# A change to a kernel

A Trainium2 kernel in raw Bass. Each change is traced through the code before it is run; then its result is given, and at the end why.

## The inputs

From the reference program:

~~~python
kernel_name = 'mk_macaron_d2_jaxref_r8_976b86'
~~~

The reference program's inputs, by name, type and shape:

~~~text
L0_attn_x: float32 [2, 1024, 128]
L0_attn_Wi: float32 [256, 128]
L0_attn_bi: float32 [128]
L0_attn_Wf: float32 [256, 128]
L0_attn_bf: float32 [128]
L0_attn_Wg: float32 [256, 128]
L0_attn_bg: float32 [128]
L0_attn_Wo: float32 [256, 128]
L0_attn_bo: float32 [128]
L0_attn_Weg: float32 [128, 128]
L0_attn_beg: float32 [128]
L0_attn_gamma: float32 [128]
L0_attn_beta: float32 [128]
L0_ffn_Wqkv: float32 [6, 128, 3072]
L0_ffn_q_scale: float32 [6, 64]
L0_ffn_k_scale: float32 [6, 64]
L0_ffn_Wo: float32 [6, 1024, 128]
L0_ffn_ln_g: float32 [6, 128]
L0_ffn_ln_b: float32 [6, 128]
L0_ffn_W1: float32 [6, 128, 682]
L0_ffn_b1: float32 [6, 682]
L0_ffn_W2: float32 [6, 341, 128]
L0_ffn_b2: float32 [6, 128]
L1_attn_weight_qkv: float32 [128, 384]
L1_attn_out_w: float32 [128, 128]
L1_attn_out_b: float32 [128]
L1_ffn_wg1: float32 [128, 32]
L1_ffn_bg1: float32 [32]
L1_ffn_wg2: float32 [32, 40]
L1_ffn_bg2: float32 [40]
L1_ffn_We: float32 [20, 128, 128]
L1_ffn_be: float32 [20, 128]
~~~

## The kernel

This version passes the check below. Parts that the changes do not touch are left out, as marked.

~~~python
from contextlib import ExitStack
import numpy as np
import concourse.bass as bass
from concourse import mybir
F32 = mybir.dt.float32
F16 = mybir.dt.float16
BF16 = mybir.dt.bfloat16
I32 = mybir.dt.int32
ALU = mybir.AluOpType
ACT = mybir.ActivationFunctionType
AX = mybir.AxisListType
P = 128
B, T = 2, 1024
NT = T // P
DEPTH, HEADS, DH, WIN = 6, 16, 64, 32
# ... lines 16 to 19 left out
INNER = HEADS * DH
FF = int(P * 4 * 2 / 3)
FFC = [(0, 128), (128, 128), (256, FF - 256)]
PAD = WIN + 1
# ... lines 24 to 27 left out
NEWTON = 12
NEG = -1e30
LV = 9
CH = 16
ROUND = 8 * CH
EXPERTS, TOPK, GH = 20, 2, 32
def rope_tables():
# ... lines 35 to 41 left out
    scale = (base[None, :] ** power[:, None]).astype(np.float32)
    scale = np.concatenate([scale, scale], -1)
# ... lines 44 to 54 left out
def rsqrt_steps(dve, done, at, v, y, t, least, add, between={}):
    k = 0
    def step(instruction):
        nonlocal k
        k += 1
        instruction.then_inc(done, 1)
        if k in between:
            between[k]()
        dve.wait_ge(done, at + k)
    step(dve.tensor_scalar(v, v, add, least, ALU.add, ALU.max))
    step(dve.tensor_scalar(y.bitcast(I32), v.bitcast(I32), 1, None, ALU.logical_shift_right))
    step(dve.tensor_scalar(y.bitcast(I32), y.bitcast(I32), -1.0, RSQRT_SEED, ALU.mult, ALU.add))
    for _ in range(3):
        step(dve.tensor_tensor(t, y, y, ALU.mult))
        step(dve.scalar_tensor_tensor(out=t, in0=t, scalar=-0.5, in1=v, op0=ALU.mult, op1=ALU.mult))
        step(dve.scalar_tensor_tensor(out=y, in0=t, scalar=1.5, in1=y, op0=ALU.add, op1=ALU.mult))
    assert k == NEWTON
# ... lines 72 to 84 left out
    def sb(name, shape, dt=F32):
        return ctx.enter_context(nc.sbuf_tensor(name, shape, dt))
# ... lines 87 to 89 left out
    def sem(name):
        if not held:
            ctx.callback(give_back)
        held.append(nc.alloc_semaphore(name=name))
        return held[-1]
# ... lines 95 to 98 left out
def load_phase(nc, c, d):
    with ExitStack() as ctx:
        sb, ps, sem = scope(nc, ctx)
        xt = sb("xt", [P, B * NT, P])
        rows = sb("rows", [P, P])
# ... lines 104 to 106 left out
        x_in, cleared, rows_in, mask_in, rest_in = sem("x_in"), sem("cleared"), sem("rows_in"), sem("mask_in"), sem("rest_in")
        ident_done, x_turned, rows_turned, copied, swapped = (
            sem("ident_done"), sem("x_turned"), sem("rows_turned"), sem("copied"), sem("swapped"))
        single = ["L0_attn_bi", "L0_attn_bf", "L0_attn_bo", "L0_attn_bg", "L0_attn_beg", "L0_attn_gamma", "L0_attn_beta", "L1_attn_out_b"]
        c.col = {name: DEPTH * LV + i for i, name in enumerate(single)}
        with nc.Block() as block:
            @block.gpsimd
            def _(pool):
                pool.memset(c.ident[:, :], 0.0).then_inc(ident_done, 1)
                pool.memset(rows[:, :], 0.0).then_inc(cleared, 1)
# ... lines 117 to 121 left out
                pool.tensor_copy(c.identb[:, :], c.ident[:, :]).then_inc(copied, 1)
                pool.memset(c.xA[:, :, 0:PAD], 0.0).then_inc(cleared, 1)
                pool.memset(c.xB[:, :, 0:PAD], 0.0).then_inc(cleared, 1)
                pool.memset(c.xA[:, :, PAD + T:], 0.0).then_inc(cleared, 1)
                pool.memset(c.ones[:, :], 1.0).then_inc(cleared, 1)
# ... lines 127 to 135 left out
            def _(act):
                act.wait_ge(cleared, 1)
                with nc.allow_non_contiguous_dma(reason="short vectors"):
# ... lines 139 to 141 left out
                    for name, row, s, w in layered:
                        act.dma_start(rows[row:DEPTH * LV:LV, 0:w], d[name][:, s:s + w]).then_inc(rows_in, 16)
# ... lines 144 to 151 left out
                for g in range(4):
                    b, t = g // 2, (g % 2) * 4
                    act.copy(c.X[:, b, PAD + t * P:PAD + (t + 4) * P], turned[g][:, :, :].rearrange("f t p -> f (t p)")).then_inc(copied, 1)
                act.wait_ge(rows_turned, 1)
                act.copy(c.cols[:, :], turned_rows[:, :]).then_inc(copied, 1)
            @block.vector
            def _(dve):
                dve.wait_ge(rest_in, 16 * 3)
                for i in range(2):
                    halves = [c.qks[:, j, :].rearrange("p (l a d) -> p l a d", a=2, d=DH // 2) for j in (i, 2 + i)]
                    for a in range(2):
                        dve.tensor_copy(halves[1][:, :, a, :], halves[0][:, :, 1 - a, :]).then_inc(swapped, 1)
            @block.tensor
            def _(pe):
# ... lines 166 to 172 left out
                pe.transpose(turned_rows[:, :], rows[:, :], c.ident[:, :]).then_inc(rows_turned, 1)
def norm_phase(nc, c, name, src, dst, affine=None):
    NGR = B * NG
    with ExitStack() as ctx:
        sb, ps, sem = scope(nc, ctx)
# ... lines 178 to 184 left out
        back = [ps(f"{name}back{g}", [P, 4 * P]) for g in range(NGR)]
        tok_ready, stat, aggr, var_ready, newton = sem(name + "tok_ready"), sem(name + "stat"), sem(name + "aggr"), sem(name + "var_ready"), sem(name + "newton")
        xn_ready, back_ready, out_done = sem(name + "xn_ready"), sem(name + "back_ready"), sem(name + "out_done")
        place = [(g // NG, PAD + (g % NG) * GT) for g in range(NGR)]
        with nc.Block() as block:
            @block.tensor
            def _(pe):
                for g, (b, s) in enumerate(place):
                    for j in range(4):
                        last = pe.transpose(tok[g][:, j, :], src[:, b, s + j * P:s + (j + 1) * P], c.ident[:, :])
                    last.then_inc(tok_ready, 1)
                for g in range(NGR):
                    pe.wait_ge(xn_ready, 4 * (g + 1))
                    for j in range(4):
                        last = pe.transpose(back[g][:, j * P:(j + 1) * P], xn[:, g, j, :], c.ident[:, :])
                    last.then_inc(back_ready, 1)
            @block.vector
            def _(dve):
                for g in range(NGR):
                    dve.wait_ge(tok_ready, g + 1)
                    for j in range(4):
                        dve.bn_stats(stats[:, g, j, :], tok[g][:, j, :]).then_inc(stat, 1)
# ... lines 207 to 213 left out
                rsqrt_steps(dve, newton, 0, var[:, :], rstd[:, :], tmp[:, :], 0.0, 1e-5)
# ... lines 215 to 219 left out
            def _(act):
                for g, (b, s) in enumerate(place):
                    act.wait_ge(back_ready, g + 1)
                    if affine:
                        gain, offset = (c.cols[:, c.col[x]:c.col[x] + 1] for x in affine)
                        act.activation(dst[:, b, s:s + GT], back[g][:, :], ACT.Identity, bias=offset, scale=gain).then_inc(out_done, 1)
                    else:
                        act.copy(dst[:, b, s:s + GT], back[g][:, :]).then_inc(out_done, 1)
def residual_phase(nc, c, name, scale):
    with ExitStack() as ctx:
        _, _, sem = scope(nc, ctx)
        done = sem(name)
        with nc.Block() as block:
            @block.vector
            def _(dve):
                for b in range(B):
                    dve.scalar_tensor_tensor(out=c.X[:, b, PAD:PAD + T], in0=c.xA[:, b, PAD:PAD + T], scalar=scale, in1=c.X[:, b, PAD:PAD + T],
                                             op0=ALU.mult, op1=ALU.add).then_inc(done, 1)
QUADS = HEADS // 4
TILES = B * NT
GROUP = 2
GCOLS = GROUP * P
GROUPS = TILES // GROUP
class TransformerSemaphores:
    def __init__(self, sem, nm):
# ... lines 245 to 248 left out
        self.table, self.cleared = sem(nm + "_table"), sem(nm + "_cleared")
# ... lines 250 to 252 left out
        self.q_ssq, self.k_ssq, self.newton = sem(nm + "_q_ssq"), sem(nm + "_k_ssq"), sem(nm + "_newton")
        self.q_sum, self.k_sum, self.q_scaled, self.k_scaled = (
            sem(nm + "_q_sum"), sem(nm + "_k_sum"), sem(nm + "_q_scaled"), sem(nm + "_k_scaled"))
        self.q_turned, self.k_turned, self.qt_ready, self.kt_ready, self.k_moved = (
# ... lines 257 to 259 left out
        self.summed = sem(nm + "_summed")
        self.inverted, self.p_scaled, self.p_turned, self.pt_ready = (
            sem(nm + "_inverted"), sem(nm + "_p_scaled"), sem(nm + "_p_turned"), sem(nm + "_pt_ready"))
        self.v_done, self.v_ready, self.pv_done = sem(nm + "_v_done"), sem(nm + "_v_ready"), sem(nm + "_pv_done")
# ... lines 264 to 271 stand in the diff
def tile_place(n):
    layer, rest = divmod(n, TILES)
    b, t = divmod(rest, NT)
    return layer, b, t
# ... lines 276 to 288 stand in the diff
        pe.wait_ge(s.xq_ready, 2 * n + 2)
        if n:
            pe.wait_ge(s.k_prod, 2 * n)
        for h in range(2):
            last = pe.matmul(qk[h], c.xq[n % 4][:, :], c.Wqk[layer % 2][:, h * 512:(h + 1) * 512], start=True, stop=True)
        last.then_inc(s.q_done, 1)
    def project_k(n):
        layer = tile_place(n)[0]
        pe.wait_ge(s.q_prod, 2 * n + 2)
        for h in range(2):
            last = pe.matmul(qk[h], c.xq[n % 4][:, :], c.Wqk[layer % 2][:, INNER + h * 512:INNER + (h + 1) * 512], start=True, stop=True)
        last.then_inc(s.k_done, 1)
    def turn_q(n):
        pe.wait_ge(s.q_scaled, n + 1)
        if n:
# ... lines 304 to 317 stand in the diff
        pe.wait_ge(s.kt_ready, 4 * n + 4)
        pe.wait_ge(s.k_moved, 2 * n + 2)
        for h in range(2):
            pe.matmul(sc[:, h * 512:(h + 1) * 512], c.identb[:, :], c.mask[:, t, :].unsqueeze(1).to_broadcast([P, 8, KEYS]),
                      start=True, stop=False, skip_group_check=True)
        for pair in range(PAIRS):
            for w in range(NW):
                last = pe.matmul(sc[WIN * w:WIN * w + WIN, pair * 2 * KEYS:(pair + 1) * 2 * KEYS],
# ... lines 326 to 329 left out
    def values(n, w):
        layer = tile_place(n)[0]
        pe.wait_ge(s.wvo_ready, 4 * (layer + 1))
        if w == 0 and n:
            pe.wait_ge(s.v_ready, 4 * n)
            before, j = divmod(n + 1, TILES)
            if before + 1 < N // TILES and 6 <= j < 8:
# ... lines 337 to 346 stand in the diff
        last.then_inc(s.v_done, 1)
# ... lines 348 to 354 stand in the diff
            last = pe.transpose(vp[:, quad * P:(quad + 1) * P], c.probs[n % 2][:, quad, pc, :, :].rearrange("p h j -> p (h j)"),
                                c.ident[:, :])
        last.then_inc(s.p_turned, 1)
    def attend(n):
        pe.wait_ge(s.v_ready, 4 * n + 4)
        pe.wait_ge(s.pt_ready, 2 * n + 2)
        if n:
            pe.wait_ge(s.x_done, n)
        first = NW * (n % 2)
        for pc in range(2):
            for quad in range(QUADS):
                for w in range(NW):
                    slot = (first + w - 1 + pc) % (2 * NW)
                    last = pe.matmul(o[WIN * w:WIN * w + WIN, 0:P], c.PT[:, pc, quad * P + WIN * w:quad * P + WIN * w + WIN],
                                     c.Vw[:, slot, quad * P:(quad + 1) * P],
                                     start=(pc == 0 and quad == 0), stop=(pc == 1 and quad == QUADS - 1), skip_group_check=True)
        last.then_inc(s.pv_done, 1)
    def turn_output(n):
        pe.wait_ge(s.o_ready, n + 1)
        pe.transpose(o[:, P:2 * P], c.at[:, :], c.ident[:, :]).then_inc(s.o_turned, 1)
    def turn_weights(layer, half):
# ... lines 376 to 380 left out
        for k in range(HALF):
            pair = half * HALF + k
            last = pe.transpose(vp[:, k * P:(k + 1) * P], c.Wv[:, pair * P:(pair + 1) * P], c.ident[:, :])
        last.then_inc(s.wv_turned, 1)
    def join_weights(layer, hq):
# ... lines 386 to 389 left out
        rows = slice(64 * par, 64 * par + 64)
        for quad in range(QUADS):
            pair = 2 * quad + hq // 2
            last = pe.matmul(vp[:, quad * P:(quad + 1) * P], c.WvT[rows, pair, :], c.Wo[rows, pair, :], start=True, stop=True)
        last.then_inc(s.wvo_done, 1)
# ... lines 395 to 476 stand in the diff
                turn_weights(layer + 1, j - 6)
            else:
                join_weights(layer + 1, j - 8)
def vector_program(dve, c, s, N):
# ... lines 481 to 487 stand in the diff
        return a.rearrange("p (h a d) -> p h a d", a=2, d=DH // 2)[:, :, ::-1, :]
    def rotate(i, n, prod):
# ... lines 490 to 526 stand in the diff
        dve.wait_ge(s.max_done, n + 1)
        if n >= 2:
            dve.wait_ge(s.p_turned, 2 * (n - 1))
        for pc in range(2):
            dve.tensor_tensor(c.probs[n % 2][:, :, pc, :, :],
                              sc.rearrange("p (q h a j) -> p q h a j", h=4, a=2, j=WIN)[:, :, :, pc, :],
                              c.mx[:, :].rearrange("p (q h) -> p q h", h=4).unsqueeze(3).to_broadcast([P, QUADS, 4, WIN]),
                              ALU.subtract).then_inc(s.centred, 1)
    def row_sums(n):
        dve.wait_ge(s.exp_done, n + 1)
        if n >= 2:
            dve.wait_ge(s.inverted, n - 1)
        dve.tensor_reduce(c.rsum[n % 2][:, :].rearrange("p (q h) -> p q h", h=4),
                          c.probs[n % 2][:, :, :, :, :].rearrange("p q a h j -> p q h a j"), AX.XY, ALU.add).then_inc(s.summed, 1)
    def invert(n):
        dve.wait_ge(s.summed, n + 1)
        if n >= 2:
            dve.wait_ge(s.p_scaled, 2 * (n - 1))
        dve.reciprocal(c.rinv[n % 2][:, :], c.rsum[n % 2][:, :]).then_inc(s.inverted, 1)
    def residual(n):
        layer, b, t = tile_place(n)
        at = PAD + t * P
        dve.wait_ge(s.o_turned, n + 1)
# ... lines 550 to 570 stand in the diff
        dve.wait_ge(s.f_lin, g + 1)
# ... lines 572 to 578 stand in the diff
    def finish(g):
        layer, b, at = group_place(g)
        k = layer * LV + 2
# ... lines 582 to 614 stand in the diff
    fa, fb = bank[:, 3072:3584], bank[:, 3584:4096]
    def square_q(n):
        act.wait_ge(s.q_done, n + 1)
        if n:
            act.wait_ge(s.q_ssq, n)
        act.activation(c.sq[:, 0:INNER], qk, ACT.Square).then_inc(s.q_sq, 1)
    def square_k(n):
        act.wait_ge(s.k_done, n + 1)
        if n:
            act.wait_ge(s.k_ssq, n)
        act.activation(c.sq[:, INNER:], qk, ACT.Square).then_inc(s.k_sq, 1)
    def take_q(n):
        if n:
            act.wait_ge(s.scored, n)
        for half in range(2):
            act.wait_ge(s.q_turned, 2 * n + half + 1)
            act.copy(c.QT[:, half * HALF:(half + 1) * HALF, :],
                     sc[:, half * 512:(half + 1) * 512].rearrange("p (k m) -> p k m", m=P)).then_inc(s.qt_ready, 1)
    def take_k(n):
        act.wait_ge(s.k_moved, 2 * n + 2)
        for half in range(2):
            act.wait_ge(s.k_turned, 2 * n + half + 1)
            for par in range(2):
                rows = slice(64 * par, 64 * par + 64)
                act.copy(c.KT[n % 2][rows, half * HALF:(half + 1) * HALF, par, WIN:],
                         sc[rows, half * 512:(half + 1) * 512].rearrange("p (k m) -> p k m", m=P)).then_inc(s.kt_ready, 1)
    def exponent(n):
        act.wait_ge(s.centred, 2 * n + 2)
        pr = c.probs[n % 2][:, :, :, :, :].rearrange("p q a h j -> p (q a h j)")
        act.activation(pr, pr, ACT.Exp).then_inc(s.exp_done, 1)
    def take_values(n, w):
        act.wait_ge(s.v_done, 4 * n + w + 1)
        if n:
            act.wait_ge(s.pv_done, n)
        act.copy(c.Vw[:, NW * (n % 2) + w, :], vp).then_inc(s.v_ready, 1)
    def take_probs(n, pc):
        act.wait_ge(s.p_turned, 2 * n + pc + 1)
        if n:
            act.wait_ge(s.pv_done, n)
        act.copy(c.PT[:, pc, :], vp).then_inc(s.pt_ready, 1)
    def take_output(n):
        act.wait_ge(s.pv_done, n + 1)
        if n:
            act.wait_ge(s.o_turned, n)
        act.copy(c.at[:, :], o[:, 0:P]).then_inc(s.o_ready, 1)
# ... lines 660 to 669 left out
    def scale(g):
        layer = group_place(g)[0]
        act.wait_ge(s.f_flipped, g + 1)
# ... lines 673 to 730 stand in the diff
        if layer >= 2:
            pool.wait_ge(s.k_prod, 2 * TILES * (layer - 1))
        scale = c.qks[:, 2 * (i % 2) + i // 2, layer * DH:(layer + 1) * DH]
        pool.tensor_tensor(c.rl[layer % 2][:, i, :].rearrange("p (t d) -> p t d", d=DH), c.rope[:, i, :, :],
                           scale.unsqueeze(1).to_broadcast([P, NT, DH]), ALU.mult).then_inc(s.table, 1)
    def shift(n):
        layer, b, t = tile_place(n)
        at = PAD + t * P
        if layer:
            pool.wait_ge(s.f_x, GROUPS * (layer - 1) + (n % TILES) // GROUP + 1)
        if n >= 4:
            pool.wait_ge(s.v_done, 4 * (n - 3))
        pool.tensor_copy(c.xq[n % 4][0:64, :], c.xA[0:64, b, at:at + P]).then_inc(s.xq_ready, 1)
        pool.wait_ge(s.xq_ready, 2 * n + 1)
        pool.tensor_copy(c.xq[n % 4][64:P, :], c.xA[64:P, b, at - 1:at - 1 + P]).then_inc(s.xq_ready, 1)
        pool.wait_ge(s.xq_ready, 2 * n + 2)
    def move_k(n):
        if n:
            pool.wait_ge(s.kt_ready, 4 * n)
        if n >= 2:
            pool.wait_ge(s.scored, n - 1)
        for par in range(2):
            rows = slice(64 * par, 64 * par + 64)
            if n % NT == 0:
                pool.memset(c.KT[n % 2][rows, :, par, 0:WIN], 0.0).then_inc(s.k_moved, 1)
            else:
                pool.tensor_copy(c.KT[n % 2][rows, :, par, 0:WIN], c.KT[1 - n % 2][rows, :, par, P:]).then_inc(s.k_moved, 1)
# ... lines 758 to 775 stand in the diff
        for pc in range(2):
            pr = c.probs[n % 2][:, :, pc, :, :]
            pool.tensor_tensor(pr, pr, c.rinv[n % 2][:, :].rearrange("p (q h) -> p q h", h=4).unsqueeze(3).to_broadcast([P, QUADS, 4, WIN]),
                               ALU.mult).then_inc(s.p_scaled, 1)
    def shift_rows(g):
        layer, b, at = group_place(g)
        pool.wait_ge(s.x_done, GROUP * (g + 1))
        if g:
            pool.wait_ge(s.f_rows, g)
        at += PAD
        pool.tensor_copy(c.fx[0:64, :], c.xB[0:64, b, at:at + GCOLS]).then_inc(s.fx_ready, 1)
        pool.wait_ge(s.fx_ready, 2 * g + 1)
        pool.tensor_copy(c.fx[64:P, :], c.xB[64:P, b, at - 1:at - 1 + GCOLS]).then_inc(s.fx_ready, 1)
        pool.wait_ge(s.fx_ready, 2 * g + 2)
# ... lines 790 to 818 stand in the diff
    for layer in range(N // TILES):
        if layer >= 2:
            sp.wait_ge(s.k_done, TILES * (layer - 1))
        sp.dma_start(c.Wqk[layer % 2][:, :], c.d["L0_ffn_Wqkv"][layer, :, 0:2 * INNER]).then_inc(s.weights_in[layer % 2], 16)
        if layer:
            sp.wait_ge(s.wvo_done, 4 * layer)
        sp.dma_start(c.Wv[:, :], c.d["L0_ffn_Wqkv"][layer, :, 2 * INNER:]).then_inc(s.stage_in, 16)
# ... lines 826 to 828 left out
        w1, w2 = c.W1[layer % 2], c.W2[layer % 2]
# ... lines 830 to 837 left out
def transformer(nc, c, nm):
    norm_phase(nc, c, nm + "n", c.X, c.xA)
    with ExitStack() as ctx:
        sb, ps, sem = scope(nc, ctx)
        c.rl = [sb(f"rl{i}" + nm, [P, 4, NT * DH]) for i in range(2)]
        c.Wqk = [sb(f"Wqk{i}" + nm, [P, 2 * INNER]) for i in range(2)]
        c.Wvo = [sb(f"Wvo{i}" + nm, [P, 4, QUADS * P]) for i in range(2)]
        c.Wv, c.Wo, c.WvT = sb("Wv" + nm, [P, INNER]), sb("Wo" + nm, [P, PAIRS, P]), sb("WvT" + nm, [P, PAIRS, P])
# ... lines 846 to 853 stand in the diff
        c.KT = [sb(f"KT{i}" + nm, [P, PAIRS, 2, WIN + P]) for i in range(2)]
        c.Vw = sb("Vw" + nm, [P, 2 * NW, QUADS * P])
        c.probs = [sb(f"probs{i}" + nm, [P, QUADS, 2, 4, WIN]) for i in range(2)]
        c.PT = sb("PT" + nm, [P, 2, QUADS * P])
        c.at = sb("at" + nm, [P, P])
        c.fx, c.fxnT = sb("fx" + nm, [P, GCOLS]), sb("fxnT" + nm, [P, GCOLS])
# ... lines 860 to 866 stand in the diff
        with nc.Block() as block:
            @block.sync
            def _(sp):
# ... lines 870 to 887 left out
def recurrence_phase(nc, c):
    with ExitStack() as ctx:
        sb, ps, sem = scope(nc, ctx)
# ... lines 891 to 893 left out
        bias = sb("gate_bias", [1, 5, P])
# ... lines 895 to 905 left out
        w_in, zeroed, w_split, table_loaded = sem("r_w_in"), sem("r_zeroed"), sem("r_w_split"), sem("r_table_loaded")
# ... lines 907 to 911 left out
        with nc.Block() as block:
            @block.sync
            def _(sp):
                for i, g in enumerate(GATES):
                    sp.dma_start(Wg[:, i, :, :], c.d[f"L0_attn_W{g}"].rearrange("(a p) n -> p a n", p=P)).then_inc(w_in, 16)
                    sp.dma_start(bias[:, i, :], c.d[f"L0_attn_b{g}"].rearrange("(a n) -> a n", a=1)).then_inc(w_in, 16)
                sp.dma_start(bias[:, 4, :], c.d["L0_attn_beg"].rearrange("(a n) -> a n", a=1)).then_inc(w_in, 16)
# ... lines 919 to 936 left out
        def tensor_steps(pe, it, first_round):
            def project(j, at, which):
                gate, part = which // 2, which % 2
# ... lines 940 to 986 left out
        with nc.Block() as block:
# ... lines 988 to 991 left out
            def _(act):
                act.activation(c.scrap[:, :], c.ones[:, 0:1], ACT.Exp).then_inc(table_loaded, 1)
        with nc.Fori(0, T // ROUND) as it:
            with nc.Block() as block:
# ... lines 996 to 999 left out
                def _(act):
                    for n in range(ROUND):
# ... lines 1002 to 1006 left out
                        act.activation(es[:, :, :].rearrange("p g b -> p (g b)"), s_bank[j][:, s * 2 * B:(s + 1) * 2 * B],
                                       ACT.Exp, scale=-1.0).then_inc(es_ready, 1)
                        act.wait_ge(o_done, n + 1)
                        act.activation(eo[:, :], o_bank[j][:, s * B:(s + 1) * B], ACT.Exp, scale=-1.0).then_inc(eo_ready, 1)
# ... lines 1011 to 1013 left out
                        act.activation(ex[:, :], e_bank[j][:, s * B:(s + 1) * B], ACT.Exp).then_inc(ex_ready, 1)
                @block.vector
                def _(dve):
                    for n in range(ROUND):
# ... lines 1018 to 1022 left out
                        dve.tensor_scalar(sg[:, :, :], es[:, :, :], 1.0, None, ALU.add).then_inc(sg_done, 1)
# ... lines 1024 to 1060 left out
                def _(pool):
                    for k in range(ROUND // CH):
                        pool.wait_ge(h_ready, (k + 1) * CH)
                        at = it * ROUND + (PAD + k * CH)
# ... lines 1065 to 1069 left out
def experts_phase(nc, c, nm):
    E, N16 = EXPERTS, B * NT
    EP = E + 8 - TOPK
    with ExitStack() as ctx:
        sb, ps, sem = scope(nc, ctx)
# ... lines 1075 to 1077 left out
        lg, pb, gates = sb("lg" + nm, [P, N16, E]), sb("pb" + nm, [P, N16, EP]), sb("gates" + nm, [P, N16, EP])
# ... lines 1079 to 1084 left out
        with ExitStack() as low:
# ... lines 1086 to 1088 left out
            w_in, small_in, h_done, gelu, logits = (sem(nm + x) for x in ("w_in", "small_in", "h_done", "gelu", "logits"))
# ... lines 1090 to 1163 left out
        with ExitStack() as low:
# ... lines 1165 to 1170 left out
            with nc.Block() as block:
# ... lines 1172 to 1205 left out
                def _(dve):
                    def add(b, t, n):
                        dve.wait_ge(turned, n + 1)
                        at = PAD + t * P
                        dve.scalar_tensor_tensor(out=c.X[:, b, bass.ds(at, P)], in0=o_ps[:, 0:P], scalar=0.5,
                                                 in1=c.X[:, b, bass.ds(at, P)], op0=ALU.mult, op1=ALU.add).then_inc(added, 1)
                    def body(b, t, n, before):
                        dve.tensor_copy(gates_now[b][:, :], gates[:, bass.ds(b * NT + t, 1), 0:E].rearrange("p n e -> p (n e)")).then_inc(gates_taken, 1)
                        dve.wait_ge(gates_taken, n + 1)
                        for e in range(E):
# ... lines 1216 to 1219 left out
                            gate, z, acc = gates_now[b][:, e:e + 1], z_ps[:, e * P:(e + 1) * P], y[b][e % 2][:, :]
# ... lines 1221 to 1226 left out
def full_attention_phase(nc, c):
    BAND = P // 4
    with ExitStack() as ctx:
        sb, ps, sem = scope(nc, ctx)
# ... lines 1231 to 1240 left out
        part = lambda i, n=1: bank[:, i * 512:(i + n) * 512]
        w_in, rounded, made, evacuated, turned_w = sem("fa_w_in"), sem("fa_rounded"), sem("fa_made"), sem("fa_evacuated"), sem("fa_turned_w")
        with nc.Block() as block:
# ... lines 1244 to 1248 left out
            def _(dve):
# ... lines 1250 to 1254 left out
                for lo in (0, P - BAND):
                    rows = slice(lo, lo + BAND)
# ... lines 1257 to 1259 left out
            def _(pe):
# ... lines 1261 to 1265 left out
                for n in range(B * NT):
                    if n % 4 == 0:
                        pe.wait_ge(evacuated, n // 4 + 1)
                    at = PAD + (n % NT) * P
# ... lines 1270 to 1276 left out
            def _(act):
                for what in range(2):
                    for g in range(4):
                        act.wait_ge(made, 4 * what + g + 1)
                        act.activation((qT, kT)[what][:, g // 2, (g % 2) * GT:(g % 2 + 1) * GT], part(4 * what + g), ACT.Copy,
                                       scale=(float(P) ** -0.5, 1.0)[what]).then_inc(evacuated, 1)
# ... lines 1283 to 1288 left out
        inverted, normed, p_turned, pt_ready = sem("fa_inverted"), sem("fa_normed"), sem("fa_p_turned"), sem("fa_pt_ready")
# ... lines 1290 to 1292 left out
        with nc.Block() as block:
# ... lines 1294 to 1308 left out
            def _(pe):
# ... lines 1310 to 1323 left out
                def attend(b, t, n):
                    pe.wait_ge(pt_ready, n + 1 + 1)
                    pe.wait_ge(y_ready, n + 1)
                    for k in range(NT):
                        last = pe.matmul(y_ps[:, 0:P], V[:, b * NT + k, :], pT[b][:, k * P:(k + 1) * P], start=(k == 0), stop=(k == NT - 1))
                    last.then_inc(y_done, 1)
# ... lines 1330 to 1344 left out
            def _(dve):
# ... lines 1346 to 1350 left out
                def rest(t, more):
# ... lines 1352 to 1357 left out
                    for b in range(B):
# ... lines 1359 to 1362 left out
                        at = t * P + PAD
                        bias = c.cols[:, c.col["L1_attn_out_b"]:c.col["L1_attn_out_b"] + 1]
# ... lines 1365 to 1368 left out
            def _(act):
                act.activation(c.scrap[:, :], c.ones[:, 0:1], ACT.Exp).then_inc(turned_w, 1)
                def exponent(b, t, n):
                    act.wait_ge(negated, n + 1)
                    if not is_zero(t):
                        act.wait_ge(p_turned, n)
                    act.activation(pr[b][:, :], s_ps[b], ACT.Exp, bias=mx[b][:, 0:1], accum_out=sm[b][:, 0:1]).then_inc(exped, 1)
# ... lines 1376 to 1388 left out
        sb, ps, sem = scope(nc, ctx)
# ... lines 1390 to 1417 left out
        sb, ps, sem = scope(nc, ctx)
# ... lines 1419 to 1423 left out
        c.X, c.xA, c.xB = (sb(x, [P, B, PAD + T + CH]) for x in ("X", "xA", "xB"))
        c.ident, c.identb = sb("ident", [P, P]), sb("identb", [P, P], BF16)
        c.ones, c.scrap = sb("ones", [P, P]), sb("scrap", [P, 1])
        c.cols = sb("cols", [P, P])
# ... lines 1428 to 1468 left out
~~~

## The check

Each version is built for the chip and then run in the instruction-level simulator with its race detector on. The run must end, and the outputs must be finite and agree with the reference within bounds. A version can fail by a data race, a semaphore race, a deadlock, NaN or inf, wrong values, a read of memory that it has not written, or a refusal by the build. The simulator fills memory that was never written with NaN and refuses most reads of bytes that still belong to an earlier tile.

## Change 1, to the kernel above

~~~diff
--- before.py
+++ after.py
@@ -264,8 +264,8 @@
         self.o_ready, self.o_turned, self.x_done = sem(nm + "_o_ready"), sem(nm + "_o_turned"), sem(nm + "_x_done")
         self.fx_ready, self.f_rows, self.f_stat, self.f_aggr = (
             sem(nm + "_fx_ready"), sem(nm + "_f_rows"), sem(nm + "_f_stat"), sem(nm + "_f_aggr"))
-        self.f_var, self.f_newton, self.f_xn, self.f_flipped = (
-            sem(nm + "_f_var"), sem(nm + "_f_newton"), sem(nm + "_f_xn"), sem(nm + "_f_flipped"))
+        self.f_var, self.table_loaded, self.f_xn, self.f_flipped = (
+            sem(nm + "_f_var"), sem(nm + "_table_loaded"), sem(nm + "_f_xn"), sem(nm + "_f_flipped"))
         self.f_xnT, self.f_gate, self.f_gelu, self.f_lin = (
             sem(nm + "_f_xnT"), sem(nm + "_f_gate"), sem(nm + "_f_gelu"), sem(nm + "_f_lin"))
         self.f_prod, self.f_out, self.f_x = sem(nm + "_f_prod"), sem(nm + "_f_out"), sem(nm + "_f_x")
@@ -276,13 +276,14 @@
 def group_place(g):
     layer, b, t = tile_place(GROUP * g)
     return layer, b, t * P
+def norm_runs(n, N):
+    return NEWTON * (n if n < N else N + (n - N) // 2)
 def tensor_program(pe, c, s, N):
     bank = c.bank
     qk = [bank[:, h * 512:(h + 1) * 512] for h in range(2)]
     vp, o = bank[:, 1024:1536], bank[:, 1536:2048]
     sc = bank[:, 2048:3072]
     fa, fb = bank[:, 3072:3584], bank[:, 3584:4096]
-    t1 = c.t1
     def project_q(n):
         layer = tile_place(n)[0]
         pe.wait_ge(s.weights_in[layer % 2], 16 * (layer // 2 + 1))
@@ -304,14 +305,14 @@
             pe.wait_ge(s.centred, 2 * n)
         for half in range(2):
             for k in range(half * HALF, (half + 1) * HALF):
-                last = pe.transpose(sc[:, k * P:(k + 1) * P], t1[:, k * P:(k + 1) * P], c.ident[:, :])
+                last = pe.transpose(sc[:, k * P:(k + 1) * P], c.t1[n % 2][:, k * P:(k + 1) * P], c.ident[:, :])
             last.then_inc(s.q_turned, 1)
     def turn_k(n):
         pe.wait_ge(s.k_scaled, n + 1)
         for half in range(2):
             pe.wait_ge(s.qt_ready, 2 * n + half + 1)
             for k in range(half * HALF, (half + 1) * HALF):
-                last = pe.transpose(sc[:, k * P:(k + 1) * P], t1[:, INNER + k * P:INNER + (k + 1) * P], c.ident[:, :])
+                last = pe.transpose(sc[:, k * P:(k + 1) * P], c.t1[n % 2][:, INNER + k * P:INNER + (k + 1) * P], c.ident[:, :])
             last.then_inc(s.k_turned, 1)
     def score(n):
         layer, b, t = tile_place(n)
@@ -337,10 +338,10 @@
                 pe.wait_ge(s.wv_ready, 2 * (before + 1) + j - 5)
             if before + 1 < N // TILES and 8 <= j < 12:
                 pe.wait_ge(s.wvo_ready, 4 * (before + 1) + j - 7)
-        if w == 1 or w == 3:
+        if w == 1:
+            pe.wait_ge(s.pt_ready, 2 * n + 2)
+        if w >= 2:
             pe.wait_ge(s.v_ready, 4 * n + w)
-        if w == 2:
-            pe.wait_ge(s.pt_ready, 2 * n + 2)
         for hq in range(4):
             last = pe.matmul(vp[WIN * hq:WIN * hq + WIN, :], c.xq[n % 4][:, WIN * w:WIN * w + WIN], c.Wvo[layer % 2][:, hq, :],
                              start=True, stop=True)
@@ -348,7 +349,7 @@
     def turn_probs(n, pc):
         pe.wait_ge(s.p_scaled, 2 * n + pc + 1)
         if pc == 0:
-            pe.wait_ge(s.v_ready, 4 * n + 2)
+            pe.wait_ge(s.v_ready, 4 * n + 1)
         else:
             pe.wait_ge(s.pt_ready, 2 * n + 1)
         for quad in range(QUADS):
@@ -395,82 +396,82 @@
     def rows(g):
         pe.wait_ge(s.fx_ready, 2 * g + 2)
         if g:
-            pe.wait_ge(s.f_x, g)
+            pe.wait_ge(s.f_prod, 3 * g)
         for j in range(GROUP):
-            last = pe.transpose(fa[:, j * P:(j + 1) * P], c.fx[:, j * P:(j + 1) * P], c.ident[:, :])
+            last = pe.transpose(fb[:, j * P:(j + 1) * P], c.fx[:, j * P:(j + 1) * P], c.ident[:, :])
         last.then_inc(s.f_rows, 1)
     def back(g):
         pe.wait_ge(s.f_xn, GROUP * (g + 1))
+        if g:
+            pe.wait_ge(s.f_x, g)
         for j in range(GROUP):
-            last = pe.transpose(fa[:, GCOLS + j * P:GCOLS + (j + 1) * P], c.fxn[:, j, :], c.ident[:, :])
+            last = pe.transpose(fa[:, j * P:(j + 1) * P], c.fxn[:, j, :], c.ident[:, :])
         last.then_inc(s.f_flipped, 1)
     def gates(g):
         layer = group_place(g)[0]
         pe.wait_ge(s.expand_in[layer % 2], 48 * (layer // 2 + 1))
         pe.wait_ge(s.f_xnT, g + 1)
-        if g:
-            pe.wait_ge(s.f_prod, 3 * g)
         for i, (at, w) in enumerate(FFC):
-            out = (fb[0:w, 0:GCOLS], fb[0:w, GCOLS:], fa[0:w, 0:GCOLS])[i]
+            out = (fb[0:w, 0:GCOLS], fb[0:w, GCOLS:], fa[0:w, GCOLS:])[i]
             last = pe.matmul(out, c.W1[layer % 2][:, FF + at:FF + at + w], c.fxnT[:, :], start=True, stop=True)
         last.then_inc(s.f_gate, 1)
     def lins(g):
         layer = group_place(g)[0]
         pe.wait_ge(s.f_gelu, 3 * g + 3)
         for i, (at, w) in enumerate(FFC):
-            out = (fb[0:w, 0:GCOLS], fb[0:w, GCOLS:], fa[0:w, GCOLS:])[i]
+            out = (fb[0:w, 0:GCOLS], fb[0:w, GCOLS:], fa[0:w, 0:GCOLS])[i]
             last = pe.matmul(out, c.W1[layer % 2][:, at:at + w], c.fxnT[:, :], start=True, stop=True)
         last.then_inc(s.f_lin, 1)
     def contract(g):
         layer = group_place(g)[0]
         pe.wait_ge(s.f_prod, 3 * g + 3)
         for i, (at, w) in enumerate(FFC):
-            last = pe.matmul(fa[:, 0:GCOLS], c.W2[layer % 2][0:w, i, :], c.fh[0:w, i, :], start=(i == 0), stop=(i == 2))
+            last = pe.matmul(fa[:, GCOLS:], c.W2[layer % 2][0:w, i, :], c.fh[0:w, i, :], start=(i == 0), stop=(i == 2))
         last.then_inc(s.f_out, 1)
     for half in range(2):
         turn_weights(0, half)
     for hq in range(4):
         join_weights(0, hq)
     G = N // GROUP
-    for i in range(N + 6):
+    for i in range(N + 7):
         new, now, old, last = i, i - 1, i - 2, i - 3
         even, g = i % 2 == 0, (i - 4) // 2
         layer, j = divmod(i, TILES)
         if new < N:
             project_q(new)
+        if 0 <= old < N:
+            values(old, 0)
+        if 0 <= last < N:
+            turn_output(last)
+        if not even and 0 <= g < G:
+            gates(g)
+        if 0 <= old < N:
+            turn_probs(old, 0)
+        if new < N:
+            project_k(new)
         if 0 <= now < N:
             turn_q(now)
-        if 0 <= last < N:
-            attend(last)
         if 0 <= old < N:
-            values(old, 0)
+            turn_probs(old, 1)
+        if even and 0 <= g < G:
+            rows(g)
+        if 0 <= old < N:
+            values(old, 1)
         if 0 <= now < N:
             turn_k(now)
-        if 0 <= last < N:
-            turn_output(last)
+        if even and 0 <= g - 1 < G:
+            contract(g - 1)
         if 0 <= old < N:
-            values(old, 1)
-        if even and 0 <= g - 1 < G:
-            lins(g - 1)
-        if not even and 0 <= g < G:
-            back(g)
-        if new < N:
-            project_k(new)
-        if 0 <= old < N:
-            turn_probs(old, 0)
+            values(old, 2)
+            values(old, 3)
         if 0 <= now < N:
             score(now)
         if 0 <= old < N:
-            turn_probs(old, 1)
-            values(old, 2)
-        if even and 0 <= g - 1 < G:
-            contract(g - 1)
+            attend(old)
         if not even and 0 <= g < G:
-            gates(g)
-        if 0 <= old < N:
-            values(old, 3)
+            lins(g)
         if even and 0 <= g < G:
-            rows(g)
+            back(g)
         if layer + 1 < N // TILES and 6 <= j < 12:
             pe.wait_ge(s.v_ready, 4 * (old + 1))
             if j < 8:
@@ -481,7 +482,7 @@
     bank = c.bank
     qk, o, sc = bank[:, 0:1024], bank[:, 1536:2048], bank[:, 2048:3072]
     fa, fb = bank[:, 3072:3584], bank[:, 3584:4096]
-    t1, t2, sq = c.t1, c.t2, c.sq
+    t2, sq = c.t2, c.sq
     def heads(a):
         return a.rearrange("p (h d) -> p h d", d=DH)
     def swapped(a):
@@ -490,37 +491,41 @@
         layer, b, t = tile_place(n)
         part = slice(i * INNER, (i + 1) * INNER)
         table = c.rl[layer % 2]
-        dve.tensor_tensor(heads(t1[:, part]), heads(qk), table[:, 2 * i, t * DH:(t + 1) * DH].unsqueeze(1).to_broadcast([P, HEADS, DH]),
+        dve.tensor_tensor(heads(c.t1[n % 2][:, part]), heads(qk), table[:, 2 * i, t * DH:(t + 1) * DH].unsqueeze(1).to_broadcast([P, HEADS, DH]),
                           ALU.mult).then_inc(prod, 1)
-        dve.tensor_tensor(t2[:, part].rearrange("p (h a d) -> p h a d", a=2, d=DH // 2), swapped(qk),
+        dve.tensor_tensor(t2[:, :].rearrange("p (h a d) -> p h a d", a=2, d=DH // 2), swapped(qk),
                           table[:, 2 * i + 1, t * DH:(t + 1) * DH].rearrange("p (a d) -> p a d", a=2).unsqueeze(1)
                           .to_broadcast([P, HEADS, 2, DH // 2]), ALU.mult).then_inc(prod, 1)
     def rotate_q(n):
         dve.wait_ge(s.table, 4 * (tile_place(n)[0] + 1))
         dve.wait_ge(s.q_sq, n + 1)
         if n:
-            dve.wait_ge(s.q_turned, 2 * n)
-            dve.wait_ge(s.q_sum, n)
+            dve.wait_ge(s.k_sum, n)
+        if n >= 2:
+            dve.wait_ge(s.q_turned, 2 * (n - 1))
         rotate(0, n, s.q_prod)
     def rotate_k(n):
         dve.wait_ge(s.k_sq, n + 1)
-        if n:
-            dve.wait_ge(s.k_turned, 2 * n)
-            dve.wait_ge(s.k_sum, n)
+        dve.wait_ge(s.q_sum, n + 1)
+        if n >= 2:
+            dve.wait_ge(s.k_turned, 2 * (n - 1))
         rotate(1, n, s.k_prod)
     def squares_q(n):
         if n:
             dve.wait_ge(s.newton, NEWTON * n)
         dve.tensor_reduce(c.ssq[:, 0:HEADS], heads(sq[:, 0:INNER]), AX.X, ALU.add).then_inc(s.q_ssq, 1)
     def squares_k(n):
-        dve.tensor_reduce(c.ssq[:, HEADS:], heads(sq[:, INNER:]), AX.X, ALU.add).then_inc(s.k_ssq, 1)
-    def norms(n):
-        dve.wait_ge(s.q_ssq, n + 1)
-        dve.wait_ge(s.k_ssq, n + 1)
+        dve.tensor_reduce(c.ssq[:, HEADS:2 * HEADS], heads(sq[:, INNER:]), AX.X, ALU.add).then_inc(s.k_ssq, 1)
+    def norms(n, g):
+        if n < N:
+            dve.wait_ge(s.q_ssq, n + 1)
+            dve.wait_ge(s.k_ssq, n + 1)
+        if g is not None:
+            dve.wait_ge(s.f_var, g + 1)
         if n:
-            dve.wait_ge(s.q_scaled, n)
-            dve.wait_ge(s.k_scaled, n)
-        rsqrt_steps(dve, s.newton, n * NEWTON, c.ssq[:, :], c.rnorm[:, :], c.ntmp[:, :], 1e-24, 0.0)
+            dve.wait_ge(s.q_scaled, min(n, N))
+            dve.wait_ge(s.k_scaled, min(n, N))
+        rsqrt_steps(dve, s.newton, norm_runs(n, N), c.ssq[:, :], c.rnorm[:, :], c.ntmp[:, :], 1e-24, 0.0)
     def largest(n):
         dve.wait_ge(s.scored, n + 1)
         dve.tensor_reduce(c.mx[:, :], sc.rearrange("p (h j) -> p h j", j=KEYS), AX.X, ALU.max).then_inc(s.max_done, 1)
@@ -550,21 +555,19 @@
         if layer:
             dve.wait_ge(s.fx_ready, 2 * (GROUPS * layer - GROUPS + (n % TILES) // GROUP + 1 + (t < NT - 1)))
         dve.tensor_tensor(c.xB[:, b, at:at + P], o[:, P:2 * P], c.xA[:, b, at:at + P], ALU.add).then_inc(s.x_done, 1)
-    def normalise(g):
+    def statistics(g):
         dve.wait_ge(s.f_rows, g + 1)
         for j in range(GROUP):
-            dve.bn_stats(c.fstat[:, j, :], fa[:, j * P:(j + 1) * P]).then_inc(s.f_stat, 1)
+            dve.bn_stats(c.fstat[:, j, :], fb[:, j * P:(j + 1) * P]).then_inc(s.f_stat, 1)
         for j in range(GROUP):
             dve.wait_ge(s.f_stat, GROUP * g + j + 1)
             dve.bn_aggr(c.fmv[:, j, :], c.fstat[:, j, :]).then_inc(s.f_aggr, 1)
-        dve.wait_ge(s.f_aggr, GROUP * (g + 1))
-        dve.tensor_copy(c.fvar[:, :], c.fmv[:, :, 1]).then_inc(s.f_var, 1)
-        dve.wait_ge(s.f_var, g + 1)
-        rsqrt_steps(dve, s.f_newton, g * NEWTON, c.fvar[:, :], c.frstd[:, :], c.ftmp[:, :], 0.0, 1e-5)
+    def normalise(g, n):
+        dve.wait_ge(s.newton, norm_runs(n, N) + NEWTON)
         if g:
             dve.wait_ge(s.f_flipped, g)
         for j in range(GROUP):
-            dve.tensor_scalar(c.fxn[:, j, :], fa[:, j * P:(j + 1) * P], c.fmv[:, j, 0:1], c.frstd[:, j:j + 1],
+            dve.tensor_scalar(c.fxn[:, j, :], fb[:, j * P:(j + 1) * P], c.fmv[:, j, 0:1], c.rnorm[:, 2 * HEADS + j:2 * HEADS + j + 1],
                               ALU.subtract, ALU.mult).then_inc(s.f_xn, 1)
     def multiply(g):
         layer = group_place(g)[0]
@@ -572,7 +575,7 @@
         if g:
             dve.wait_ge(s.f_out, g)
         for i, (at, w) in enumerate(FFC):
-            lin = (fb[0:w, 0:GCOLS], fb[0:w, GCOLS:], fa[0:w, GCOLS:])[i]
+            lin = (fb[0:w, 0:GCOLS], fb[0:w, GCOLS:], fa[0:w, 0:GCOLS])[i]
             k = layer * LV + 3 + i
             dve.scalar_tensor_tensor(out=c.fh[0:w, i, :], in0=lin, scalar=c.cols[0:w, k:k + 1], in1=c.fg[0:w, i, :],
                                      op0=ALU.add, op1=ALU.mult).then_inc(s.f_prod, 1)
@@ -582,33 +585,36 @@
         dve.wait_ge(s.f_out, g + 1)
         if at + GCOLS < T:
             dve.wait_ge(s.xq_ready, 2 * GROUP * (g + 1) + 2)
-        dve.scalar_tensor_tensor(out=c.xA[:, b, PAD + at:PAD + at + GCOLS], in0=fa[:, 0:GCOLS], scalar=c.cols[:, k:k + 1],
+        dve.scalar_tensor_tensor(out=c.xA[:, b, PAD + at:PAD + at + GCOLS], in0=fa[:, GCOLS:], scalar=c.cols[:, k:k + 1],
                                  in1=c.xB[:, b, PAD + at:PAD + at + GCOLS], op0=ALU.add, op1=ALU.add).then_inc(s.f_x, 1)
     G = N // GROUP
-    for i in range(N + 6):
+    for i in range(N + 7):
         new, now, old, last = i, i - 1, i - 2, i - 3
         even, g = i % 2 == 0, (i - 4) // 2
-        if new < N:
-            rotate_q(new)
-            squares_q(new)
-        if 0 <= last < N:
-            residual(last)
+        if 0 <= old < N:
+            row_sums(old)
+            invert(old)
         if even and 0 <= g - 1 < G:
             multiply(g - 1)
         if new < N:
+            rotate_q(new)
+        if 0 <= last < N:
+            residual(last)
+        if new < N:
+            squares_q(new)
             rotate_k(new)
+        if even and 0 <= g < G:
+            statistics(g)
+        if new < N:
+            squares_k(new)
+        if new < N or even and 0 <= g < G:
+            norms(new, g if even and 0 <= g < G else None)
         if 0 <= now < N:
             largest(now)
+        if even and 0 <= g < G:
+            normalise(g, new)
         if even and 0 <= g - 1 < G:
             finish(g - 1)
-        if new < N:
-            squares_k(new)
-            norms(new)
-        if 0 <= now < N:
-            row_sums(now)
-            invert(now)
-        if even and 0 <= g < G:
-            normalise(g)
 def scalar_program(act, c, s, N):
     bank = c.bank
     qk, vp, o, sc = bank[:, 0:1024], bank[:, 1024:1536], bank[:, 1536:2048], bank[:, 2048:3072]
@@ -673,58 +679,64 @@
         if g:
             act.wait_ge(s.f_lin, g)
         k = layer * LV
-        act.activation(c.fxnT[:, :], fa[:, GCOLS:], ACT.Identity, bias=c.cols[:, k + 1:k + 2], scale=c.cols[:, k:k + 1]).then_inc(s.f_xnT, 1)
+        act.activation(c.fxnT[:, :], fa[:, 0:GCOLS], ACT.Identity, bias=c.cols[:, k + 1:k + 2], scale=c.cols[:, k:k + 1]).then_inc(s.f_xnT, 1)
     def gelu(g):
         layer = group_place(g)[0]
         act.wait_ge(s.f_gate, g + 1)
         if g:
             act.wait_ge(s.f_prod, 3 * g)
         for i, (at, w) in enumerate(FFC):
-            gate = (fb[0:w, 0:GCOLS], fb[0:w, GCOLS:], fa[0:w, 0:GCOLS])[i]
+            gate = (fb[0:w, 0:GCOLS], fb[0:w, GCOLS:], fa[0:w, GCOLS:])[i]
             k = layer * LV + 6 + i
             act.activation(c.fg[0:w, i, :], gate, ACT.Gelu, bias=c.cols[0:w, k:k + 1]).then_inc(s.f_gelu, 1)
+        act.activation(c.scrap[:, :], c.ones[:, 0:1], ACT.Exp).then_inc(s.table_loaded, 1)
+    def variance(g, n):
+        act.wait_ge(s.f_aggr, GROUP * (g + 1))
+        act.wait_ge(s.newton, norm_runs(n, N))
+        act.activation(c.ssq[:, 2 * HEADS:], c.fmv[:, :, 1], ACT.Identity, bias=c.eps[:, :]).then_inc(s.f_var, 1)
     for half in range(2):
         take_weights(0, half)
     for hq in range(4):
         keep_weights(0, hq)
     G = N // GROUP
-    for i in range(N + 6):
+    for i in range(N + 7):
         new, now, old, last = i, i - 1, i - 2, i - 3
         even, g = i % 2 == 0, (i - 4) // 2
         layer, j = divmod(i, TILES)
-        if new < N:
-            square_q(new)
-        if 0 <= now < N:
-            take_q(now)
-        if 0 <= last < N:
-            take_output(last)
         if 0 <= old < N:
-            take_values(old, 0)
-        if 0 <= now < N:
-            take_k(now)
-        if 0 <= old < N:
-            take_values(old, 1)
+            exponent(old)
         if not even and 0 <= g < G:
             scale(g)
         if new < N:
+            square_q(new)
+        if 0 <= old < N:
+            take_values(old, 0)
+            take_probs(old, 0)
+        if new < N:
             square_k(new)
+        if 0 <= now < N:
+            take_q(now)
         if 0 <= old < N:
-            take_probs(old, 0)
             take_probs(old, 1)
+            take_values(old, 1)
+        if 0 <= now < N:
+            take_k(now)
+        if even and 0 <= g < G:
+            variance(g, new)
+        if 0 <= old < N:
             take_values(old, 2)
-        if 0 <= now < N:
-            exponent(now)
+            take_values(old, 3)
+        if not even and 0 <= g < G:
+            gelu(g)
         if 0 <= old < N:
-            take_values(old, 3)
+            take_output(old)
         if layer + 1 < N // TILES and 6 <= j < 12:
             if j < 8:
                 take_weights(layer + 1, j - 6)
             else:
                 keep_weights(layer + 1, j - 8)
-        if not even and 0 <= g < G:
-            gelu(g)
 def pool_program(pool, c, s, N):
-    t1, t2 = c.t1, c.t2
+    t2 = c.t2
     def heads(a):
         return a.rearrange("p (h d) -> p h d", d=DH)
     def tables(layer, i):
@@ -758,18 +770,22 @@
             pool.wait_ge(s.k_moved, 2 * n + par + 1)
     def add_q(n):
         pool.wait_ge(s.q_prod, 2 * n + 2)
-        pool.tensor_tensor(t1[:, 0:INNER], t1[:, 0:INNER], t2[:, 0:INNER], ALU.add).then_inc(s.q_sum, 1)
+        t1 = c.t1[n % 2][:, 0:INNER]
+        pool.tensor_tensor(t1, t1, t2[:, :], ALU.add).then_inc(s.q_sum, 1)
     def add_k(n):
         pool.wait_ge(s.k_prod, 2 * n + 2)
-        pool.tensor_tensor(t1[:, INNER:], t1[:, INNER:], t2[:, INNER:], ALU.add).then_inc(s.k_sum, 1)
+        t1 = c.t1[n % 2][:, INNER:]
+        pool.tensor_tensor(t1, t1, t2[:, :], ALU.add).then_inc(s.k_sum, 1)
     def norm_q(n):
         pool.wait_ge(s.newton, NEWTON * (n + 1))
         pool.wait_ge(s.q_sum, n + 1)
-        pool.tensor_tensor(heads(t1[:, 0:INNER]), heads(t1[:, 0:INNER]), c.rnorm[:, 0:HEADS].unsqueeze(2).to_broadcast([P, HEADS, DH]),
+        t1 = heads(c.t1[n % 2][:, 0:INNER])
+        pool.tensor_tensor(t1, t1, c.rnorm[:, 0:HEADS].unsqueeze(2).to_broadcast([P, HEADS, DH]),
                            ALU.mult).then_inc(s.q_scaled, 1)
     def norm_k(n):
         pool.wait_ge(s.k_sum, n + 1)
-        pool.tensor_tensor(heads(t1[:, INNER:]), heads(t1[:, INNER:]), c.rnorm[:, HEADS:].unsqueeze(2).to_broadcast([P, HEADS, DH]),
+        t1 = heads(c.t1[n % 2][:, INNER:])
+        pool.tensor_tensor(t1, t1, c.rnorm[:, HEADS:2 * HEADS].unsqueeze(2).to_broadcast([P, HEADS, DH]),
                            ALU.mult).then_inc(s.k_scaled, 1)
     def norm_probs(n):
         pool.wait_ge(s.inverted, n + 1)
@@ -790,29 +806,32 @@
     for buf in c.KT:
         pool.memset(buf[:, :, :, :], 0.0).then_inc(s.cleared, 1)
     pool.memset(c.Vw[:, :, :], 0.0).then_inc(s.cleared, 1)
-    pool.wait_ge(s.cleared, 3)
+    pool.memset(c.ssq[:, :], 1.0).then_inc(s.cleared, 1)
+    pool.memset(c.eps[:, :], 1e-5).then_inc(s.cleared, 1)
+    pool.wait_ge(s.cleared, 5)
     shift(0)
     for i in range(4):
         tables(0, i)
     G = N // GROUP
-    for i in range(N + 6):
+    for i in range(N + 7):
         new, now, old, last = i, i - 1, i - 2, i - 3
         even, g = i % 2 == 0, (i - 4) // 2
         layer, j = divmod(i, TILES)
-        if 0 <= now < N:
-            move_k(now)
+        if 0 <= old < N:
+            norm_probs(old)
+        if even and 0 <= g < G:
+            shift_rows(g)
         if new < N:
             add_q(new)
-        if even and 0 <= g < G:
-            shift_rows(g)
         if new + 1 < N:
             shift(new + 1)
         if new < N:
             add_k(new)
+        if new < N:
+            move_k(new)
+        if new < N:
             norm_q(new)
             norm_k(new)
-        if 0 <= now < N:
-            norm_probs(now)
         if layer + 1 < N // TILES and 8 <= j < 12:
             tables(layer + 1, j - 8)
 def sync_program(sp, c, s, N):
@@ -846,8 +865,10 @@
         c.W1 = [sb(f"W1{i}" + nm, [P, 2 * FF]) for i in range(2)]
         c.W2 = [sb(f"W2{i}" + nm, [P, 3, P]) for i in range(2)]
         c.xq = [sb(f"xq{i}" + nm, [P, P]) for i in range(4)]
-        c.t1, c.t2, c.sq = (sb(x + nm, [P, 2 * INNER]) for x in ("t1", "t2", "sq"))
-        c.ssq, c.rnorm, c.ntmp = (sb(x + nm, [P, 2 * HEADS]) for x in ("ssq", "rnorm", "ntmp"))
+        c.t1 = [sb(f"t1{i}" + nm, [P, 2 * INNER]) for i in range(2)]
+        c.t2, c.sq = sb("t2" + nm, [P, INNER]), sb("sq" + nm, [P, 2 * INNER])
+        c.ssq, c.rnorm, c.ntmp = (sb(x + nm, [P, 2 * HEADS + GROUP]) for x in ("ssq", "rnorm", "ntmp"))
+        c.eps = sb("eps" + nm, [P, 1])
         c.mx = sb("mx" + nm, [P, HEADS])
         c.rsum, c.rinv = ([sb(f"{x}{i}" + nm, [P, HEADS]) for i in range(2)] for x in ("rsum", "rinv"))
         c.QT = sb("QT" + nm, [P, PAIRS, P])
@@ -860,7 +881,6 @@
         c.fxn = sb("fxn" + nm, [P, GROUP, P])
         c.fg, c.fh = sb("fg" + nm, [P, 3, GCOLS]), sb("fh" + nm, [P, 3, GCOLS])
         c.fstat, c.fmv = sb("fstat" + nm, [P, GROUP, 6]), sb("fmv" + nm, [P, GROUP, 2])
-        c.fvar, c.frstd, c.ftmp = (sb(x + nm, [P, GROUP]) for x in ("fvar", "frstd", "ftmp"))
         c.bank = ps("banks" + nm, [P, 8 * 512])
         s = TransformerSemaphores(sem, nm)
         N = DEPTH * TILES
~~~

### Trace

1. Hunks in order.
 - Semaphores: `f_newton` becomes `table_loaded`.
 - `norm_runs` is new.
 - PE: `t1` becomes `c.t1[n % 2]`; the `vp` waits are renumbered; `rows` moves to `fb`, `back` to `fa[:, 0:GCOLS]`; gate chunk 3 and `contract` take `fa[:, GCOLS:]`, lin chunk 3 takes `fa[:, 0:GCOLS]`; loop reordered, N+7 trips.
 - DVE: `t2` is one half wide; `ssq` has 34 columns; `norms(n, g)` also serves the feed-forward norm; `statistics` and `normalise` are split.
 - ACT: new `variance` and a dummy Exp into `c.scrap`; reordered.
 - Pool: `t1`/`t2` operands, two memsets, `cleared` 5, `move_k(new)`.
 - Allocations: two `t1`, a smaller `t2`, `eps`; `fvar`, `frstd`, `ftmp` removed.

2. Shared `t2`. Can `rotate_k(n)` overwrite the q product before Pool adds it? It waits `q_sum >= n+1`, incremented by `add_q(n)`, its reader. `rotate_q(n)` waits `k_sum >= n`, from `add_k(n-1)`. For n=0 there is no earlier reader. Both directions are closed.

3. Two `t1` buffers. `rotate_q(n)` writes `t1[n%2]`, last read by `turn_q(n-2)`, whose increments bring `q_turned` to 2(n-1), the value waited for. `k_turned` matches. At n=2 the value is 2, after `turn_q(0)`. Pool's add and scale are ordered by `q_sum`/`k_sum` waits.

4. `vp`, bank 2. The new order is values 0, probs 0, probs 1, values 1, 2, 3. Waits: values 0 `v_ready >= 4n`; probs 0 `4n+1`; probs 1 `pt_ready >= 2n+1`; values 1 `pt_ready >= 2n+2`; values 2 and 3 `v_ready >= 4n+2` and `4n+3`. ACT takes them in that order. `turn_weights` at i=6 waits `v_ready >= 4*(old+1)` = 20, after all of tile 4. The next `values(old, 0)` has n+1 = i-1, so its wv/wvo wait names the previous trip. One reader precedes every overwrite.

5. Banks 6 and 7, group g, with i=4+2g. `rows(g)` writes `fb` after `f_prod >= 3g`, which covers `multiply(g-1)`. `contract(g-1)` then writes `fa[:, GCOLS:]`; `finish(g-1)` reads it; `back(g)` waits `f_x >= g`, so PE does not write bank 6 under that read. `gates(g)` waits `f_xnT`, which follows ACT's read of `fa[:, 0:GCOLS]` and, through `f_flipped` and `f_xn`, DVE's read of `fb`. `lins(g)` waits `f_gelu >= 3g+3`. `contract(g)` waits `f_prod >= 3g+3`. The Trainium skill reports a collision for two engines in one bank and quadrant; every pair here has a semaphore between.

6. Does a start flag destroy a sum? `contract` issues its three matmuls back to back, so no other group opens in bank 6 between them. `attend` starts once per 32-partition quadrant. The partial sums survive.

7. The merged Newton run. Who writes `ssq[:, 32:34]` before trip 0 reads it? `pool.memset(c.ssq[:, :], 1.0)`, with `cleared` 5 waited before `tables`; DVE reaches `squares_q(0)` only after `table >= 4`. At i=4, `variance(0, 4)` waits `f_aggr >= 2` and `newton >= 48`, that is, four completed runs; `norms` then waits `f_var >= 1`. On odd trips the stale columns are positive and harmless. The variance lane gets 1e-5 from `eps`, and the 1e-24 floor does not bite.

8. Tail counts. N=96, G=48. Trips 96 and 98 carry g=46 and 47; `norm_runs` gives 96·12=1152 and 97·12=1164. The runs end at 1164 and 1176, as `normalise` waits. `min(n, N)` keeps `q_scaled` at 96. Trip 99 does `gates(47)` and `lins(47)`; trip 100 `multiply`, `contract`, `finish`. Nothing is dropped.

9. Can the Newton run of trip 5 rewrite `rnorm[:, 32:34]` while `normalise(0)` of trip 4 still reads? PE's `back(0)` waits `f_xn >= 2`, then issues `project_q(5)`; `q_done` leads to `q_sq >= 6`, which `rotate_q(5)` waits on before `norms(5)`. For `fmv`, `f_rows(g+1)` comes after `back(g)`; for `fstat`, `f_var` covers the aggregation. These waits order the reuse.

10. Deadlock, trip i even. PE: `project_q` needs `k_prod` 2i, from the previous trip. `turn_output(last)` needs `take_output` of ACT's previous trip. `turn_probs(old, 0)` needs Pool's first call, fed by DVE's first calls and ACT's `exponent(old)`. Pool's `shift_rows(g)` needs `residual(last)`, which DVE issues before `rotate_k`, the first DVE call needing `add_q(i)`. `rows(g)` then opens `statistics`. `variance` follows `take_k(now)`, which needs `turn_k(now)`, itself on `k_scaled` from Pool's previous trip and `k_moved` from `move_k(now)`, also previous. Pool's `move_k(i)` waits `kt_ready >= 4i`, met by that same `take_k`, and nothing before it waits for `norm_q(i)`. `largest(now)` needs `score(now)`, behind values 3, whose ACT takes follow `variance`; DVE issues `statistics` earlier. `back(g)` gets `f_xn` and `f_x` from the end of DVE's trip. On odd trips `gates` uses ACT's early `scale`, and `lins` uses `gelu` after `take_values(old, 3)`. No cycle is found.

11. `attend(old)` waits `x_done >= old`, given by `residual(last)` in the same trip; its `o_turned` comes from earlier in PE's trip. `take_output(old)` waits `pv_done >= old+1` and `o_turned >= old`. For `KT`, `move_k(n)` waits `scored >= n-1`, after `score(n-2)`. `shift(i+1)` waits `v_done >= 4(i-2)`, from values of tile i-3, previous trip. All are reached.

12. The dummy Exp rewrites `c.scrap` 48 times and nobody waits on `table_loaded`. Is that an unordered pair? Both writers are ACT, which the Trainium skill calls strict FIFO, and `gelu(g+1)` waits `f_gate`, reached after round trips through later ACT increments. No engine reads `scrap` here. A strict same-engine detector is the remaining doubt.

13. Space. Two `t1` add 8192 bytes, `t2` gives back 4096, small tiles about nothing. Transformer tiles sum to about 164,460. Outer tiles come to 27,548, plus `qks` 6144, `rope` 8192 and a bf16 mask 1024, inferred from use: about 207,370 against about 208 KiB. The outer list is partly left out, but about 5.5 KB stay free.

14. Operands: `variance` reads `fmv` in SBUF with a [P,1] fp32 bias; Pool touches only SBUF. These are legal.

15. The riskiest new access is the shared `rnorm`/`ssq` tail, closed by `act.wait_ge(s.newton, norm_runs(n, N))` and the `f_var` wait. With no fault found, the forecast is a pass, with small doubts over `scrap` and space.

Verdict before the run: it passes the check (chance of passing: 85 in 100).

### Result

The version passed the check. It also gave the right result on a Trainium2 chip.

## Why change 1 passed

A near version deadlocked:

~~~text
DeadlockException: Deadlock detected!
simulate(): machine quiescent with 6 timeline(s) still parked — deadlock:
  Core 0: ACT waits for DVE, DVE waits for ACT.
  The program has branches, so an instruction said to be still to come may never run.
  Core 0: ACT is stuck at I-28553 (Activation, kernel.py:694): a_newton (Sem121) is 1164 and must be >= 1176. DVE I-23925 (TensorScalarPtr, kernel.py:64) would add 1, but comes 1 instruction after I-23924, where DVE is stuck; 11 more instructions would add to it.
[cut]
~~~

From that version to this one:

~~~diff
--- before.py
+++ after.py
@@ -277,4 +277,6 @@
     layer, b, t = tile_place(GROUP * g)
     return layer, b, t * P
+def norm_runs(n, N):
+    return NEWTON * (n if n < N else N + (n - N) // 2)
 def tensor_program(pe, c, s, N):
     bank = c.bank
@@ -524,5 +526,5 @@
             dve.wait_ge(s.q_scaled, min(n, N))
             dve.wait_ge(s.k_scaled, min(n, N))
-        rsqrt_steps(dve, s.newton, n * NEWTON, c.ssq[:, :], c.rnorm[:, :], c.ntmp[:, :], 1e-24, 0.0)
+        rsqrt_steps(dve, s.newton, norm_runs(n, N), c.ssq[:, :], c.rnorm[:, :], c.ntmp[:, :], 1e-24, 0.0)
     def largest(n):
         dve.wait_ge(s.scored, n + 1)
@@ -562,5 +564,5 @@
             dve.bn_aggr(c.fmv[:, j, :], c.fstat[:, j, :]).then_inc(s.f_aggr, 1)
     def normalise(g, n):
-        dve.wait_ge(s.newton, NEWTON * (n + 1))
+        dve.wait_ge(s.newton, norm_runs(n, N) + NEWTON)
         if g:
             dve.wait_ge(s.f_flipped, g)
@@ -691,5 +693,5 @@
     def variance(g, n):
         act.wait_ge(s.f_aggr, GROUP * (g + 1))
-        act.wait_ge(s.newton, NEWTON * n)
+        act.wait_ge(s.newton, norm_runs(n, N))
         act.activation(c.ssq[:, 2 * HEADS:], c.fmv[:, :, 1], ACT.Identity, bias=c.eps[:, :]).then_inc(s.f_var, 1)
     for half in range(2):
~~~

The weak place is the tail, where the merged Newton run stops happening every trip. With N=96 it runs on trips 0 to 95, then only on 96 and 98, since trip 97 meets neither side of `if new < N or even and 0 <= g < G:`. Before trip 98, 97 runs have finished, so `newton` stands at 97·12 = 1164.

The near version waited in `variance` for `NEWTON * n`, which is 1176 at n=98. The message shows this: ACT stuck with `a_newton` at 1164 "and must be >= 1176". The missing 12 increments belong to the DVE run of that same trip (I-23925 and "11 more instructions"). DVE is parked one instruction earlier, likely at `dve.wait_ge(s.f_var, g + 1)`, which only the blocked `variance` can satisfy.

The passing version uses `NEWTON * (n if n < N else N + (n - N) // 2)`. This gives 1152 at trip 96 and 1164 at trip 98. The base in `rsqrt_steps` and the wait in `normalise` use the same count, so the last run goes from 1164 to 1176 and `normalise` waits for 1176. The rule comes from the code: a wait must not ask for more increments than can be issued before it, and here it asks for every run completed so far.

The trace in hindsight. The forecast was right. Step 8 decided it: it recounted 1152 and 1164 as starting values and 1164 and 1176 as ends, exactly the place where the near version stopped. Step 7 checked the same wait at trip 4 (48), and step 10 traced the steady trips for cycles. 

Step 9 argues reuse of `rnorm` through `project_q(5)`; at trip 98 no such call exists, and `f_rows` for g=47, issued after `back(46)`, carries the order instead. Step 13 rested on left-out lines for `qks`, `rope` and the mask. The pass settles its space doubt, and the simulator's acceptance settles the `scrap` doubt of step 12 for the detector.

To carry over. When a per-trip semaphore producer is merged with work that continues past the main loop's range, recount the completed runs on each tail trip and compare them with every wait and base value that uses the trip number.
